# A change to a kernel

A Trainium2 kernel in raw Bass. Each change is traced through the code before it is run; then its result is given, and at the end why.

## The inputs

From the reference program:

~~~python
kernel_name = 'mk_flamingo_gated_d1_seqx_r4_2e12b6'
~~~

The reference program's inputs, by name, type and shape:

~~~text
x: float32 [2, 512, 256]
ctx_1024: float32 [2, 1024, 256]
mask_BxSxS2_bk1: bool [2, 512, 1024]
g_xattn: float32 [1]
g_ffn: float32 [1]
L0_xattn_Wq: float32 [256, 1024]
L0_xattn_Wk: float32 [256, 1024]
L0_xattn_Wv: float32 [256, 1024]
L0_xattn_Wo: float32 [1024, 256]
L0_xattn_bo: float32 [256]
L0_ffn_Wg: float32 [256, 8]
L0_ffn_bg: float32 [8]
L0_ffn_W1: float32 [8, 256, 256]
L0_ffn_b1: float32 [8, 256]
L0_ffn_W2: float32 [8, 256, 256]
L0_ffn_b2: float32 [8, 256]
~~~

## The kernel

This version passes the check below. Parts that the changes do not touch are left out, as marked.

~~~python
from contextlib import ExitStack
import math
import concourse.bass as bass
from concourse import mybir
ALU = mybir.AluOpType
ACT = mybir.ActivationFunctionType
AX = mybir.AxisListType
F32 = mybir.dt.float32
BF16 = mybir.dt.bfloat16
I32 = mybir.dt.int32
U8 = mybir.dt.uint8
U16 = mybir.dt.uint16
F32R = mybir.dt.float32r
P = 128
EPS = 1e-5
def flamingo_kernel(nc, x, ctx_in, mask, g_xattn, g_ffn, wq, wk, wv, wo, bo, wg, bg, w1, b1, w2, b2, out):
    B, N, D = x.shape
    S = ctx_in.shape[1]
    INNER = wq.shape[1]
    DH = 64
    H = INNER // DH
    E, _, I = w1.shape
    SCALE = DH ** -0.5
    BIG = 3.3e38
    DC = D // P
    IC = I // P
    QT = N // P
    TT = B * QT
    T = B * N
    CK = 256
    KT = CK // P
    NC = S // CK
    M = INNER // P
    PER = 2 * M
    UNITS = 1 + M // 2 + KT * INNER // 512
    UNITS_ACT = 1 + M // 2 + 2
    UNITS_DVE = M // 2 + 2
    NT = TT + E
    RW = D + 4
    MEAN, VAR, RSTD, TOKEN = D, D + 1, D + 2, D + 3
    NOWHERE = T
    sorted_rows = nc.dram_tensor("sorted_rows", [NT * P, RW], F32, kind="Internal").ap()
    with ExitStack() as stack:
        def sb(name, shape, dt=F32):
            return stack.enter_context(nc.sbuf_tensor(name, shape, dt))
        def sem(name):
            return stack.enter_context(nc.semaphore(name))
# ... lines 48 to 55 left out
        gate_in = sb("gate_in", [P, 2])
        gate = sb("gate", [P, 2])
        rows = sb("rows", [P, TT, RW])
        x_sb = rows[:, :, 0:D]
        mask_sb = sb("mask_sb", [P, TT, S], U8)
        ident = sb("ident", [P, P])
        ident_bf = sb("ident_bf", [P, P], BF16)
        ones = sb("ones", [P, P])
        before = sb("before", [P, P])
        e_before = sb("e_before", [P, E, E])
        tile_start = sb("tile_start", [P, TT])
        tile_no = sb("tile_no", [1, NT + 2])
        empty_row = sb("empty_row", [P, RW])
# ... lines 69 to 85 left out
        k_hi = sb("k_hi", [P, M, 2, CK], F32R)
        k_lo = sb("k_lo", [P, M, 2, CK], F32R)
        v_sb = sb("v_sb", [P, KT, INNER])
        maskneg = sb("maskneg", [P, QT, CK], BF16)
        probs = sb("probs", [P, 2, 2, 2, CK])
        pT = sb("pT", [P, 2, 2, KT, CK])
        ctxT = pT[:, 0, 0]
        xn = pT[:].rearrange("p a h k n -> p (a h k n)").rearrange("p (t d) -> p t d", d=D)
        cmax = sb("cmax", [P, 2, 2, 2])
        negm = sb("negm", [P, QT, H])
        lsum = sb("lsum", [P, QT, H])
        r_col = sb("r_col", [P, 2, 2, 2])
        rinv = sb("rinv", [P, 2, 2, 2, DH])
        rinv_b = sb("rinv_b", [P, 2, CK])
        negm_run = sb("negm_run", [P, QT, H])
# ... lines 101 to 115 left out
        def over_probs(shape, dt=F32):
            size = math.prod(shape[1:])
            part = routing[0:shape[0], routed[0]:routed[0] + size]
            routed[0] += size
            if dt != F32:
                part = part.bitcast(dt)
            if len(shape) == 2:
                return part
            return part.rearrange("p (a b) -> p a b", a=shape[1]) if len(shape) == 3 else part
# ... lines 125 to 129 left out
        earlier = over_probs([P, TT, E])
# ... lines 131 to 150 left out
        s_bank = [stack.enter_context(nc.psum_tensor(f"s_bank{i}", [P, 2, 512], F32)) for i in range(2)]
        one_bank = [stack.enter_context(nc.psum_tensor(f"bank{i}", [P, 512], F32)) for i in range(4)]
        bank = [s_bank[0][:, 0], s_bank[0][:, 1], s_bank[1][:, 0], s_bank[1][:, 1]] + [b[:] for b in one_bank]
        s_x = [sem(f"s_x{b}") for b in range(B)]
        s_wq = sem("s_wq")
        s_mask = [sem(f"s_mask{b}") for b in range(B)]
# ... lines 157 to 159 left out
        ident_ready = sem("ident_ready")
        pool_step = sem("pool_step")
# ... lines 162 to 173 left out
        xb_ready = sem("xb_ready")
        proj_ps = sem("proj_ps")
        proj_act = sem("proj_act")
        proj_dve = sem("proj_dve")
        mask_ready = sem("mask_ready")
        scores_ready = sem("scores_ready")
        cmax_done = sem("cmax_done")
        negm_ready = sem("negm_ready")
        probs_ready = sem("probs_ready")
        ptrans_ready = sem("ptrans_ready")
        pT_act = sem("pT_act")
        pT_dve = sem("pT_dve")
        r_col_ready = sem("r_col_ready")
# ... lines 187 to 197 left out
        attn_done = sem("attn_done")
# ... lines 199 to 235 left out
        def chunk_dst(u):
            if u == 0:
                return ctxT.rearrange("p c k -> p (c k)")
            v = u - 1 - M // 2
            half = INNER // 512
            return v_sb[:, v // half, (v % half) * 512:(v % half + 1) * 512]
        head_rows = [slice(r * DH, (r + 1) * DH) for r in range(2)]
        def k_parts(k, u, rows_of):
            for r in range(2):
                yield (k[head_rows[rows_of[r]], 2 * u - 2:2 * u, r, :],
                       bank[u % 4][head_rows[r], :].rearrange("p (m k) -> p m k", k=CK))
        block = stack.enter_context(nc.Block())
        @block.sync
        def _(sp):
            def load_x(b):
                sp.dma_start(x_sb[:, b * QT:(b + 1) * QT, :],
                             x[b].rearrange("(q p) d -> p q d", p=P)).then_inc(s_x[b], 16)
            def load_mask(b):
                sp.dma_start(mask_sb[:, b * QT:(b + 1) * QT, :],
                             mask[b].rearrange("(q p) k -> p q k", p=P)).then_inc(s_mask[b], 16)
            load_x(0)
            sp.dma_start(wq_sb[:], wq.rearrange("(c p) n -> p c n", p=P)).then_inc(s_wq, 16)
            load_mask(0)
            for b in range(1, B):
                load_x(b)
                load_mask(b)
            sp.dma_start(wk_sb, wk.rearrange("(c p) n -> p c n", p=P)).then_inc(s_wkv, 16)
            sp.dma_start(wv_sb, wv.rearrange("(c p) n -> p c n", p=P)).then_inc(s_wkv, 16)
            done = sp.alloc_register("sp_done")
            sp.reg_mov(done, 0)
            left = sp.alloc_register("sp_left")
            chunk = sp.alloc_register("sp_chunk")
            for b in range(B):
                sp.wait_ge(visit_ready, b + 1)
                sp.reg_mov(left, sp.value_load(visit[0:1, b * (NC + 2):b * (NC + 2) + 1], min_val=1, max_val=NC))
                sp.reg_mov(chunk, sp.value_load(visit[0:1, b * (NC + 2) + 1:b * (NC + 2) + 2], min_val=0,
                                                max_val=NC - 1))
                with sp.Fori(0, NC) as i:
                    with sp.If(sp.snap(left) > 0):
                        c = sp.snap(chunk, min_val=0, max_val=NC - 1)
                        n = sp.snap(done)
                        sp.wait_ge(proj_ps, n * UNITS + 1)
                        sp.dma_start(ctx_sb[:], ctx_in[b, bass.ds(c * CK, CK), :]
                                     .rearrange("(t p) d -> p t d", p=P)).then_inc(s_ctx, 16)
                        sp.reg_mov(chunk, sp.value_load(visit[0:1, bass.ds(i + (b * (NC + 2) + 2), 1)], min_val=0,
                                                        max_val=NC - 1))
                        sp.reg_add(done, done, 1)
                        sp.reg_add(left, left, -1)
                    with sp.Else():
                        sp.nop()
                if b == 0:
                    sp.dma_start(wo_sb[:], wo.rearrange("(m p) d -> p m d", p=P)).then_inc(s_wo, 16)
                    sp.wait_ge(empty_ready, 2)
                    sp.dma_start(sorted_rows.rearrange("(t p) r -> p t r", p=P),
                                 empty_row[:].unsqueeze(1).broadcast_to([P, NT, RW])).then_inc(s_empty, 16)
            sp.wait_ge(x2_ready, QT)
            sp.dma_start(b2_sb, b2.unsqueeze(0).broadcast_to([P, E, D])).then_inc(s_b2, 16)
            n = sp.snap(done)
            sp.wait_ge(proj_ps, n * UNITS + 1)
            sp.dma_start(w1_sb, w1.rearrange("e (c p) i -> p e c i", p=P)).then_inc(s_w1, 16)
            sp.wait_ge(attn_done, B)
            sp.dma_start(b1_sb, b1.unsqueeze(0).broadcast_to([P, E, I])).then_inc(s_b1, 16)
            sp.dma_start(w2_sb, w2.rearrange("e (c p) d -> p e c d", p=P)).then_inc(s_w2, 16)
            sp.wait_ge(s_sorted, 16 * TT)
            sp.dma_start(srow[:, 0:2, :], sorted_rows[0:2 * P, :].rearrange("(t p) r -> p t r", p=P))\
                .then_inc(s_rows, 16)
            with sp.Fori(1, NT // 2) as i:
                sp.wait_ge(s_rows, i * 16)
                sp.dma_start(srow[:, bass.ds(2 * i, 2), :],
                             sorted_rows[bass.ds(2 * i * P, 2 * P), :].rearrange("(t p) r -> p t r", p=P))\
                    .then_inc(s_rows, 16)
            sp.wait_ge(s_rows, 16 * (NT // 2))
        @block.gpsimd
        def _(pool):
            nc.gpsimd.memset(ident[:], 0.0).then_inc(pool_step, 1)
            nc.gpsimd.memset(ident_bf[:], 0.0).then_inc(pool_step, 1)
            nc.gpsimd.memset(eps[:], EPS).then_inc(ident_ready, 1)
            nc.gpsimd.memset(ones[:], 1.0).then_inc(ident_ready, 1)
            for e in range(E):
                nc.gpsimd.memset(first_w[:, e:e + 1], float(E - e)).then_inc(ident_ready, 1)
            pool.wait_ge(pool_step, 2)
            for m in (ident, ident_bf):
                nc.gpsimd.affine_select(out=m[:], in_=m[:], compare_op=ALU.not_equal, fill=1.0, base=0,
                                        pattern=[[-1, P]], channel_multiplier=1).then_inc(ident_ready, 1)
            nc.gpsimd.iota(rows[:, :, TOKEN:RW].rearrange("p t o -> p (t o)").bitcast(I32), pattern=[[P, TT]], base=0,
                           channel_multiplier=1)
            nc.gpsimd.iota(tile_start[:], pattern=[[P, TT]], base=0, channel_multiplier=0,
                           allow_small_or_imprecise_dtypes=True)
            nc.gpsimd.iota(tile_no[:], pattern=[[1, NT + 2]], base=0, channel_multiplier=0,
                           allow_small_or_imprecise_dtypes=True)
            nc.gpsimd.iota(e_before[:], pattern=[[-1, E], [1, E]], base=0, channel_multiplier=0,
                           allow_small_or_imprecise_dtypes=True)
            nc.gpsimd.memset(before[:], 1.0).then_inc(pool_step, 1)
            pool.wait_ge(pool_step, 3)
            nc.gpsimd.tensor_scalar(e_before[:], e_before[:], 0.0, None, ALU.is_lt)
            nc.gpsimd.affine_select(out=before[:], in_=before[:], compare_op=ALU.is_gt, fill=0.0, base=0,
                                    pattern=[[1, P]], channel_multiplier=-1).then_inc(route_const, 1)
            nc.gpsimd.memset(k_lo[:].bitcast(F32), 0.0).then_inc(zeroed, 1)
            nc.gpsimd.memset(empty_row[:, 0:TOKEN], 0.0).then_inc(empty_ready, 1)
            nc.gpsimd.memset(empty_row[:, TOKEN:RW].bitcast(I32), NOWHERE).then_inc(empty_ready, 1)
            pool.wait_ge(gate_ready, 1)
            pool.wait_ge(ln_ready, TT)
            nc.gpsimd.tensor_scalar(bo_sb[:], bo_sb[:], gate[:, 0:1], None, ALU.mult).then_inc(pool_step, 1)
            pool.wait_ge(pool_step, 4)
            nc.gpsimd.tensor_tensor(x_sb, x_sb, bo_sb[:].unsqueeze(1).broadcast_to([P, TT, D]),
                                    ALU.add).then_inc(xb_ready, 1)
            pool.wait_ge(s_b2, 16)
            nc.gpsimd.tensor_scalar(b2_sb, b2_sb, gate[:, 1:2], None, ALU.mult).then_inc(b2_ready, 1)
            pool.wait_ge(s_empty, 16)
            pool.wait_ge(place_ready, 1)
            for tt in range(TT):
                nc.gpsimd.indirect_dma_start(out=sorted_rows, in_=rows[:, tt, :], in_offset=None,
                                             out_offset=bass.IndirectOffsetOnAxis(ap=place[:, tt:tt + 1], axis=0))\
                    .then_inc(s_sorted, 16)
            out_rows = out.rearrange("b n d -> (b n) d")
            pool.wait_ge(table_ready, 1)
            written = pool.alloc_register("pool_written")
            pool.reg_mov(written, 0)
            used = pool.value_load(pairs[0:1, 0:1], min_val=TT // 2, max_val=NT // 2)
            for i in range(NT // 2):
                with pool.If(used > i):
                    for s in range(2 * i, 2 * i + 2):
                        pool.wait_ge(y_taken, s + 3)
                        nc.gpsimd.indirect_dma_start(out=out_rows, in_=srow[:, s, 0:D], in_offset=None,
                                                     out_offset=bass.IndirectOffsetOnAxis(
                                                         ap=srow[:, s, TOKEN:RW].bitcast(I32), axis=0),
                                                     bounds_check=T - 1, oob_is_err=False).then_inc(s_out, 16)
                    pool.reg_add(written, written, 32)
                with pool.Else():
                    pool.nop()
            pool.wait_ge(s_out, pool.snap(written))
        @block.scalar
        def _(act):
            act.dma_start(gate_in[:, 0:1], g_xattn.unsqueeze(0).broadcast_to([P, 1])).then_inc(s_small, 16)
            act.dma_start(gate_in[:, 1:2], g_ffn.unsqueeze(0).broadcast_to([P, 1])).then_inc(s_small, 16)
            act.dma_start(bo_sb[:], bo.unsqueeze(0).broadcast_to([P, D])).then_inc(s_small, 16)
            act.dma_start(bg_sb[:], bg.unsqueeze(0).broadcast_to([P, E])).then_inc(s_small, 16)
            act.dma_start(wg_sb[:], wg.rearrange("(c p) e -> p c e", p=P)).then_inc(s_small, 16)
            act.wait_ge(ident_ready, E + 4)
            nc.scalar.activation(warm[:], eps[:], ACT.Sqrt)
            def std1(b):
                act.wait_ge(var_ready, b + 1)
                nc.scalar.activation(std[:, b * QT:(b + 1) * QT],
                                     rows[:, b * QT:(b + 1) * QT, VAR:VAR + 1].rearrange("p t o -> p (t o)"), ACT.Sqrt,
                                     bias=eps[:]).then_inc(std_ready, 1)
            def std2(tt):
                act.wait_ge(var_ready, B + tt + 1)
                nc.scalar.activation(std[:, tt:tt + 1], rows[:, tt, VAR:VAR + 1], ACT.Sqrt,
                                     bias=eps[:]).then_inc(std_ready, 1)
            def take_xt2(tt):
                act.wait_ge(xt2_ps, tt + 1)
                nc.scalar.copy(xnT[:, :, tt * P:(tt + 1) * P],
                               bank[2 + tt % 2][:, 0:D].rearrange("p (c n) -> p c n", c=DC)).then_inc(xt2_sb, 1)
# ... lines 389 to 397 left out
            for b in range(B):
# ... lines 399 to 418 left out
                with act.Fori(0, NC) as i:
                    with act.If(act.snap(left) > 0):
# ... lines 421 to 431 left out
                        def take_v(u):
                            act.wait_ge(proj_ps, units + (u + 2))
                            nc.scalar.copy(chunk_dst(u), bank[u - 1]).then_inc(proj_act, 1)
                        take_v(1 + M // 2)
                        def take_pT(u):
                            act.wait_ge(ptrans_ready, g * 2 + (2 * u + 1))
                            act.wait_ge(o_ready, g + (max(u - 1, 0) + 1))
                            nc.scalar.copy(pT[:, u % 2, 0].rearrange("p t n -> p (t n)"), bank[4]).then_inc(pT_act, 1)
                        def take_rinv(u):
                            act.wait_ge(rinv_ps, g + (u + 1))
                            act.wait_ge(o_taken, g + (max(u - 1, 0) + 1))
                            nc.scalar.copy(rinv_b[:, u % 2, :], bank[7][:, 0:CK]).then_inc(rinv_taken, 1)
                        for u in range(PER):
                            m, j = u // 2, u % 2
                            act.wait_ge(negm_ready, g + (u + 1))
                            for i in range(2):
                                if i == 1 and u >= 1:
                                    take_pT(u - 1)
                                if i == 0 and u >= 2:
                                    act.wait_ge(ptrans_ready, g * 2 + 2 * (u - 1))
                                for h in range(2):
                                    col = negm[:, 2 * j + i, 2 * m + h:2 * m + h + 1]
                                    last = nc.scalar.activation(probs[:, u % 2, i, h, :],
                                                                s_bank[u % 2][:, i, h * CK:(h + 1) * CK], ACT.Exp,
                                                                bias=col, scale=SCALE,
                                                                accum_out=lsum[:, 2 * j + i, 2 * m + h:2 * m + h + 1])
                            last.then_inc(probs_ready, 1)
                            if u == 0:
                                take_v(3 + M // 2)
                            if u >= 1:
                                take_rinv(u - 1)
# ... lines 463 to 499 left out
        def _(dve):
# ... lines 501 to 503 left out
            def then(ins):
                steps[0] += 1
                ins.then_inc(dve_step, 1)
                dve.wait_ge(dve_step, steps[0])
            def variance(tiles):
                for t in tiles:
                    last = nc.vector.bn_stats(stats[:, t, :], x_sb[:, t, :])
                then(last)
                for t in tiles:
                    last = nc.vector.bn_aggr(rows[:, t, MEAN:MEAN + 2], stats[:, t, :])
                last.then_inc(var_ready, 1)
            def norm(a, z, dst, ready):
                stds[0] += 1
                dve.wait_ge(std_ready, stds[0])
                then(nc.vector.reciprocal(rows[:, a:z, RSTD:RSTD + 1].rearrange("p t o -> p (t o)"), std[:, a:z]))
                for t in range(a, z):
                    nc.vector.tensor_scalar(dst[:, t, :], x_sb[:, t, :], rows[:, t, MEAN:MEAN + 1],
                                            rows[:, t, RSTD:RSTD + 1], ALU.subtract, ALU.mult).then_inc(ready, 1)
            def take_q(b, m):
                dve.wait_ge(q_hi_ready, (b * M + m + 1) * 2)
                for h in range(2):
                    nc.vector.tensor_tensor(q_parts[head_rows[1 - h], m, h, :], bank[m % 4][head_rows[h], :],
                                            q_parts[head_rows[h], m, h, :].bitcast(F32), ALU.subtract)\
                        .then_inc(q_lo_ready, 1)
# ... lines 528 to 579 left out
            def route(b):
                half = slice(b * QT, (b + 1) * QT)
                shape = [P, QT, E]
                dve.wait_ge(logit_ps, b + 1)
                then(nc.vector.tensor_tensor(logits[:, half], bank[4 + b][:, 0:QT * E]
                                             .rearrange("p (t e) -> p t e", e=E),
                                             bg_sb[:].unsqueeze(1).broadcast_to(shape), ALU.add))
                then(nc.vector.tensor_reduce(lmax[:, half], logits[:, half], AX.X, ALU.max))
                then(nc.vector.tensor_tensor(ismax[:, half], logits[:, half],
                                             lmax[:, half].unsqueeze(2).broadcast_to(shape), ALU.is_equal))
                then(nc.vector.tensor_tensor(ismax[:, half], ismax[:, half],
                                             first_w[:].unsqueeze(1).broadcast_to(shape), ALU.mult))
                then(nc.vector.tensor_reduce(lmax[:, half], ismax[:, half], AX.X, ALU.max))
                then(nc.vector.tensor_tensor(onehot[:, half], ismax[:, half],
                                             lmax[:, half].unsqueeze(2).broadcast_to(shape), ALU.is_equal))
                if b == 0:
                    then(nc.vector.memset(earlier[:, 0, :], 0.0))
                    for tt in range(1, QT + 1):
                        then(nc.vector.tensor_tensor(earlier[:, tt, :], earlier[:, tt - 1, :], onehot[:, tt - 1, :],
                                                     ALU.add))
                else:
                    nc.vector.tensor_reduce(count, onehot.rearrange("p t e -> p e t"), AX.X, ALU.add)\
                        .then_inc(count_ready, 1)
            def after_attention(b):
                for tt in range(b * QT, (b + 1) * QT):
                    dve.wait_ge(wo_ready, tt + 1)
                    nc.vector.scalar_tensor_tensor(x_sb[:, tt, :], bank[6 + tt % 2][:, 0:D], gate[:, 0:1], x_sb[:, tt, :],
                                                   ALU.mult, ALU.add).then_inc(x2_ready, 1)
                    dve.wait_ge(x2_ready, tt + 1)
                    variance([tt])
                    norm(tt, tt + 1, xn2, xn2_ready)
                    if tt == QT + 1:
                        route(0)
            for b in range(B):
# ... lines 614 to 628 left out
                with dve.Fori(0, NC) as i:
                    with dve.If(dve.snap(left) > 0):
                        c = dve.snap(chunk, min_val=0, max_val=NC - 1)
                        n = dve.snap(done)
                        slot = dve.snap(dve.snap(later, min_val=0, max_val=1) * (B - b) + b, min_val=0, max_val=B)
                        units = n * UNITS
                        g = n * PER
                        dve.wait_ge(scores_ready, g + 1)
                        nc.vector.tensor_scalar(maskneg[:], mask_sb[:, b * QT:(b + 1) * QT, bass.ds(c * CK, CK)],
                                                -BIG, None, ALU.mult).then_inc(mask_ready, 1)
                        dve.reg_mov(chunk, dve.value_load(visit[0:1, bass.ds(i + (b * (NC + 2) + 2), 1)], min_val=0,
                                                        max_val=NC - 1))
                        for u in range(1, 1 + M // 2):
                            dve.wait_ge(proj_act, n * UNITS_ACT + (u + 1))
# ... lines 643 to 645 left out
                        def take_v(u):
                            dve.wait_ge(proj_ps, units + (u + 2))
                            nc.vector.tensor_copy(chunk_dst(u), bank[u - 1]).then_inc(proj_dve, 1)
                        def take_max(u):
                            m, j = u // 2, u % 2
                            dve.wait_ge(scores_ready, g + (u + 2))
                            nc.vector.tensor_reduce(cmax[:, u % 2], s_bank[u % 2][:].rearrange("p i (h k) -> p i h k", h=2),
                                                    AX.X, ALU.max).then_inc(cmax_done, 1)
                            dve.wait_ge(cmax_done, g + (u + 1))
                            nc.vector.tensor_scalar(negm[:, 2 * j:2 * j + 2, 2 * m:2 * m + 2], cmax[:, u % 2], -SCALE,
                                                    None, ALU.mult).then_inc(negm_ready, 1)
                        def take_sum(u):
                            m, j = u // 2, u % 2
                            dve.wait_ge(probs_ready, g + (u + 1))
                            nc.vector.reciprocal(r_col[:, u % 2], lsum[:, 2 * j:2 * j + 2, 2 * m:2 * m + 2])\
                                .then_inc(r_col_ready, 1)
                            dve.wait_ge(r_col_ready, g + (u + 1))
                            nc.vector.tensor_copy(rinv[:, u % 2], r_col[:, u % 2].unsqueeze(3)
                                                  .broadcast_to([P, 2, 2, DH]))\
                                .then_inc(rinv_ready, 1)
                        def take_pT(u):
                            dve.wait_ge(ptrans_ready, g * 2 + (2 * u + 2))
                            dve.wait_ge(o_ready, g + (max(u - 1, 0) + 1))
                            nc.vector.tensor_copy(pT[:, u % 2, 1].rearrange("p t n -> p (t n)"), bank[5]).then_inc(pT_dve, 1)
                        def take_o(u):
                            m, j = u // 2, u % 2
                            dve.wait_ge(o_ready, g + (u + 2))
                            dve.wait_ge(rinv_taken, g + (u + 1))
                            dst = oT[:].rearrange("p s m n -> p s (m n)")[:, bass.ds(slot, 1),
                                                                          m * N + j * CK:m * N + (j + 1) * CK]
                            nc.vector.tensor_tensor(dst.rearrange("p s n -> p (s n)"), bank[6][:, 0:CK], rinv_b[:, u % 2, :],
                                                    ALU.mult).then_inc(o_taken, 1)
                        take_v(2 + M // 2)
                        take_max(0)
                        take_v(4 + M // 2)
                        for u in range(PER):
                            if u + 1 < PER:
                                take_max(u + 1)
                            take_sum(u)
                            take_pT(u)
# ... lines 686 to 690 left out
                        with dve.If(dve.snap(later) > 0):
                            k = dve.snap(merges)
                            ks = k * 6
                            nc.vector.tensor_tensor(negm_new[:], negm_run[:], negm[:], ALU.min).then_inc(merge_step, 1)
                            dve.wait_ge(merge_step, ks + 1)
                            nc.vector.tensor_tensor(w_old[:], negm_new[:], negm_run[:], ALU.subtract)
                            nc.vector.tensor_tensor(w_new[:], negm_new[:], negm[:], ALU.subtract).then_inc(merge_arg, 1)
                            dve.wait_ge(merge_exp, k + 1)
                            nc.vector.tensor_copy(negm_run[:], negm_new[:])
                            nc.vector.tensor_tensor(w_old[:], w_old[:], l_run[:], ALU.mult)
                            nc.vector.tensor_tensor(w_new[:], w_new[:], lsum[:], ALU.mult).then_inc(merge_step, 1)
                            dve.wait_ge(merge_step, ks + 2)
                            nc.vector.tensor_tensor(l_run[:], w_old[:], w_new[:], ALU.add).then_inc(merge_step, 1)
                            dve.wait_ge(merge_step, ks + 3)
                            nc.vector.reciprocal(l_inv[:], l_run[:]).then_inc(merge_step, 1)
                            dve.wait_ge(merge_step, ks + 4)
                            nc.vector.tensor_tensor(w_old[:], w_old[:], l_inv[:], ALU.mult)
                            nc.vector.tensor_tensor(w_new[:], w_new[:], l_inv[:], ALU.mult).then_inc(merge_step, 1)
                            dve.wait_ge(merge_step, ks + 5)
                            def widen(m):
                                for a, w in enumerate((w_old, w_new)):
                                    last = nc.vector.tensor_copy(w_wide[:, m % 2, a], w[:, :, 2 * m:2 * m + 2]
                                                                 .unsqueeze(3).broadcast_to([P, QT, 2, DH]))
                                last.then_inc(merge_w, 1)
# ... lines 715 to 730 left out
                            nc.vector.tensor_copy(negm_run[:], negm[:])
                            nc.vector.tensor_copy(l_run[:], lsum[:]).then_inc(state_copied, 1)
                            dve.wait_ge(state_copied, b + 1)
                        dve.reg_mov(later, 1)
                    with dve.Else():
                        dve.nop()
                nc.vector.memset(cmax[:], 0.0).then_inc(attn_done, 1)
            after_attention(B - 1)
            route(1)
            for tt in range(QT + 1, TT):
                then(nc.vector.tensor_tensor(earlier[:, tt, :], earlier[:, tt - 1, :], onehot[:, tt - 1, :], ALU.add))
            dve.wait_ge(rank_ps, 1)
            then(nc.vector.tensor_tensor(fills, bank[4][:, E:2 * E].unsqueeze(2).broadcast_to([P, E, TT]),
# ... lines 744 to 766 left out
            def norm_pair(i):
                dve.wait_ge(s_rows, i * 16 + 16)
                for s in range(2):
                    row = srow[:, bass.ds(2 * i + s, 1), :].rearrange("p t r -> p (t r)")
                    nc.vector.tensor_scalar(sxn[:, s, :], row[:, 0:D], row[:, MEAN:MEAN + 1], row[:, RSTD:RSTD + 1],
                                            ALU.subtract, ALU.mult).then_inc(sxn_ready, 1)
            def take_sxT(i):
                for s in range(2):
                    dve.wait_ge(sxT_ps, 2 * i + (s + 1))
                    nc.vector.tensor_copy(sxT[:, s, :], bank[s][:, 0:D]).then_inc(sxT_ready, 1)
            next_experts = [dve.alloc_register(f"dve_expert{s}") for s in range(2)]
            def load_experts(i):
                code = dve.value_load(expert_code[0:1, bass.ds(i, 1)], min_val=0, max_val=E * E - 1)
                dve.reg_mov(next_experts[0], code % E)
                dve.reg_mov(next_experts[1], code // E)
            def expert_pair(i, more):
                with dve.If(dve.snap(left) > 0):
                    experts = [dve.snap(r, min_val=0, max_val=E - 1) for r in next_experts]
                    for s, e in enumerate(experts):
                        dve.wait_ge(h_ps, 2 * i + (s + 1))
                        nc.vector.tensor_tensor(h_pre[:, s, :], bank[2 + s][:, 0:I],
                                                b1_sb[:, bass.ds(e, 1), :].rearrange("p e i -> p (e i)"),
                                                ALU.add).then_inc(h_pre_ready, 1)
                    if more:
                        norm_pair(i + 1)
                    out_rows = [srow[:, bass.ds(2 * i + s, 1), :].rearrange("p t r -> p (t r)")[:, 0:D] for s in range(2)]
                    for row, e in zip(out_rows, experts):
                        nc.vector.tensor_tensor(row, row, b2_sb[:, bass.ds(e, 1), :].rearrange("p e d -> p (e d)"),
                                                ALU.add).then_inc(b2_added, 1)
                    if more:
                        take_sxT(i + 1)
                        load_experts(i + 1)
                    for s, row in enumerate(out_rows):
                        dve.wait_ge(b2_added, 2 * i + (s + 1))
                        dve.wait_ge(y_ps, 2 * i + (s + 3))
                        nc.vector.scalar_tensor_tensor(row, bank[6 + s][:, 0:D], gate[:, 1:2], row, ALU.mult,
                                                       ALU.add).then_inc(y_taken, 1)
                    dve.reg_add(left, left, -1)
                with dve.Else():
# ... lines 806 to 815 left out
        @block.tensor
        def _(pe):
            pe.sem_inc(proj_ps, 1)
            pe.sem_inc(scores_ready, 1)
            pe.sem_inc(o_ready, 1)
            pe.sem_inc(y_ps, 2)
            pe.wait_ge(ident_ready, E + 4)
            def xn_transposes(b):
                for i in range(QT):
                    pe.wait_ge(ln_ready, b * QT + i + 1)
                    for c in range(DC):
                        last = nc.tensor.transpose(bank[4 + c][:, i * P:(i + 1) * P],
                                                   xn[:, b * QT + i, c * P:(c + 1) * P], ident[:])
                        if i == QT - 1:
                            last.then_inc(pro_ps, 1)
            def visit_sum(b):
                pe.wait_ge(visit_part, b + 1)
                nc.tensor.matmul(bank[6 - b][0:1, 0:NC], ones[:, 0:1], visit_p[:, b, :], start=True, stop=True)\
                    .then_inc(visit_ps, 1)
# ... lines 835 to 843 left out
            def project_tile(tt):
                b, q = tt // QT, tt % QT
                if q >= 2:
                    pe.wait_ge(x2_ready, tt - 1)
                for m in range(M):
                    last = nc.tensor.matmul(bank[6 + tt % 2][:, 0:D], oT[:, b, m, q * P:(q + 1) * P], wo_sb[:, m, :],
                                            start=(m == 0), stop=(m == M - 1))
                last.then_inc(wo_ready, 1)
            def output_projection(b):
                pe.wait_ge(s_wo, 16)
                pe.wait_ge(attn_done, b + 1)
                for q in range(QT):
                    project_tile(b * QT + q)
                pe.wait_ge(x2_ready, (b + 1) * QT)
            def xn2_transposes(tt):
                pe.wait_ge(xn2_ready, tt + 1)
                if tt >= 2:
                    pe.wait_ge(xt2_sb, tt - 1)
                for c in range(DC):
                    last = nc.tensor.transpose(bank[2 + tt % 2][:, c * P:(c + 1) * P], xn2[:, tt, c * P:(c + 1) * P],
                                               ident[:])
                last.then_inc(xt2_ps, 1)
            def tile_logits(tt):
                pe.wait_ge(xt2_sb, tt + 1)
                for c in range(DC):
                    last = nc.tensor.matmul(bank[4 + tt // QT][:, (tt % QT) * E:(tt % QT + 1) * E], xnT[:, c, tt * P:(tt + 1) * P],
                                            wg_sb[:, c, :], start=(c == 0), stop=(c == DC - 1))
                return last
            for b in range(B):
# ... lines 873 to 892 left out
                with pe.Fori(0, NC) as i:
                    with pe.If(pe.snap(left) > 0):
# ... lines 895 to 914 left out
                        def project_v(units):
                            pe.wait_ge(o_taken, g + 1)
                            for u in units:
                                v = u - 1 - M // 2
                                t, half = v // (INNER // 512), v % (INNER // 512)
                                for c in range(DC):
                                    last = nc.tensor.matmul(bank[4 + v], ctxT[:, c, t * P:(t + 1) * P],
                                                            wv_sb[:, c, half * 512:(half + 1) * 512],
                                                            start=(c == 0), stop=(c == DC - 1))
                                last.then_inc(proj_ps, 1)
                        def scores(u):
                            if u >= 2:
                                pe.wait_ge(probs_ready, g + (u - 1))
                            m, j = u // 2, u % 2
                            for i in range(2):
                                q = 2 * j + i
                                s = s_bank[u % 2][:, i, :]
                                nc.tensor.matmul(s.rearrange("p (h k) -> p h k", h=2), ident_bf[:],
                                                 maskneg[:, q, :].unsqueeze(1).broadcast_to([P, 2, CK]),
                                                 start=True, stop=False)
                                for h in range(2):
                                    for k in (k_lo, k_hi):
                                        last = nc.tensor.matmul(s[:, h * CK:(h + 1) * CK],
                                                                q_parts[:, m, h, q * P:(q + 1) * P], k[:, m, h, :],
                                                                start=False, stop=(h == 1 and k is k_hi))
                            last.then_inc(scores_ready, 1)
                        def transposes(u):
                            pe.wait_ge(probs_ready, g + (u + 1))
                            if u >= 1:
                                pe.wait_ge(pT_act, g + u)
                                pe.wait_ge(pT_dve, g + u)
                            for h in range(2):
                                for t in range(KT):
                                    for i in range(2):
                                        last = nc.tensor.transpose(bank[4 + h][:, t * CK + i * P:t * CK + (i + 1) * P],
                                                                   probs[:, u % 2, i, h, t * P:(t + 1) * P], ident[:])
                                last.then_inc(ptrans_ready, 1)
# ... lines 952 to 967 left out
                                    last = nc.tensor.matmul(bank[6][h * DH:(h + 1) * DH, 0:CK],
                                                            v_sb[:, t, (2 * m + h) * DH:(2 * m + h + 1) * DH],
                                                            pT[:, u % 2, h, t, :], start=(t == 0), stop=(t == KT - 1))
                            last.then_inc(o_ready, 1)
                        project_v(range(1 + M // 2, 3 + M // 2))
                        pe.wait_ge(proj_dve, ud + M // 2)
                        pe.wait_ge(mask_ready, n + 1)
                        scores(0)
                        project_v(range(3 + M // 2, UNITS))
                        scores(1)
                        pe.wait_ge(proj_act, ua + UNITS_ACT)
                        pe.wait_ge(proj_dve, ud + UNITS_DVE)
                        for u in range(PER):
# ... lines 981 to 1007 left out
            for tt in range(QT):
                xn2_transposes(tt)
            pe.wait_ge(attn_done, B)
            project_tile(QT)
            for tt in range(QT):
# ... lines 1013 to 1025 left out
            nc.tensor.matmul(bank[4][:, 0:E], before[:], count, start=True, stop=True)
            nc.tensor.matmul(bank[4][:, E:2 * E], ones[:], count, start=True, stop=True).then_inc(rank_ps, 1)
            pe.wait_ge(s_w1, 16)
            pe.wait_ge(s_w2, 16)
# ... lines 1030 to 1032 left out
            def load_experts(i):
                code = pe.value_load(expert_code[0:1, bass.ds(i, 1)], min_val=0, max_val=E * E - 1)
                pe.reg_mov(next_experts[0], code % E)
                pe.reg_mov(next_experts[1], code // E)
            def pair_transposes(i):
                for s in range(2):
                    pe.wait_ge(sxn_ready, 2 * i + (s + 1))
                    for c in range(DC):
                        last = nc.tensor.transpose(bank[s][:, c * P:(c + 1) * P], sxn[:, s, c * P:(c + 1) * P], ident[:])
                    last.then_inc(sxT_ps, 1)
# ... lines 1043 to 1078 left out
_INS = ['x', 'ctx_1024', 'mask_BxSxS2_bk1', 'g_xattn', 'g_ffn', 'L0_xattn_Wq', 'L0_xattn_Wk', 'L0_xattn_Wv',
        'L0_xattn_Wo', 'L0_xattn_bo', 'L0_ffn_Wg', 'L0_ffn_bg', 'L0_ffn_W1', 'L0_ffn_b1', 'L0_ffn_W2', 'L0_ffn_b2']
def kernel(**inputs):
# ... lines 1082 to 1087 left out
    for name in _INS:
        a = _np.ascontiguousarray(inputs[name])
        arrays[f"in_{name}_dram"] = a
        args.append(nc.dram_tensor(f"in_{name}_dram", a.shape, _mybir.dt.from_np(a.dtype), kind="ExternalInput").ap())
    shape = inputs['x'].shape
    args.append(nc.dram_tensor("out_0_dram", shape, _mybir.dt.float32, kind="ExternalOutput").ap())
# ... lines 1094 to 1097 left out
~~~

## The check

Each version is built for the chip and then run in the instruction-level simulator with its race detector on. The run must end, and the outputs must be finite and agree with the reference within bounds. A version can fail by a data race, a semaphore race, a deadlock, NaN or inf, wrong values, a read of memory that it has not written, or a refusal by the build. The simulator fills memory that was never written with NaN and refuses most reads of bytes that still belong to an earlier tile.

## Change 1, to the kernel above

~~~diff
--- before.py
+++ after.py
@@ -22,6 +22,7 @@
     E, _, I = w1.shape
     SCALE = DH ** -0.5
     BIG = 3.3e38
+    LARGEST = 3.4e38
     DC = D // P
     IC = I // P
     QT = N // P
@@ -59,7 +60,6 @@
         x_sb = rows[:, :, 0:D]
         mask_sb = sb("mask_sb", [P, TT, S], U8)
         ident = sb("ident", [P, P])
-        ident_bf = sb("ident_bf", [P, P], BF16)
         ones = sb("ones", [P, P])
         before = sb("before", [P, P])
         e_before = sb("e_before", [P, E, E])
@@ -91,7 +91,7 @@
         pT = sb("pT", [P, 2, 2, KT, CK])
         ctxT = pT[:, 0, 0]
         xn = pT[:].rearrange("p a h k n -> p (a h k n)").rearrange("p (t d) -> p t d", d=D)
-        cmax = sb("cmax", [P, 2, 2, 2])
+        cmax = sb("cmax", [P, 1])
         negm = sb("negm", [P, QT, H])
         lsum = sb("lsum", [P, QT, H])
         r_col = sb("r_col", [P, 2, 2, 2])
@@ -177,7 +177,6 @@
         proj_dve = sem("proj_dve")
         mask_ready = sem("mask_ready")
         scores_ready = sem("scores_ready")
-        cmax_done = sem("cmax_done")
         negm_ready = sem("negm_ready")
         probs_ready = sem("probs_ready")
         ptrans_ready = sem("ptrans_ready")
@@ -308,15 +307,13 @@
         @block.gpsimd
         def _(pool):
             nc.gpsimd.memset(ident[:], 0.0).then_inc(pool_step, 1)
-            nc.gpsimd.memset(ident_bf[:], 0.0).then_inc(pool_step, 1)
             nc.gpsimd.memset(eps[:], EPS).then_inc(ident_ready, 1)
             nc.gpsimd.memset(ones[:], 1.0).then_inc(ident_ready, 1)
             for e in range(E):
                 nc.gpsimd.memset(first_w[:, e:e + 1], float(E - e)).then_inc(ident_ready, 1)
-            pool.wait_ge(pool_step, 2)
-            for m in (ident, ident_bf):
-                nc.gpsimd.affine_select(out=m[:], in_=m[:], compare_op=ALU.not_equal, fill=1.0, base=0,
-                                        pattern=[[-1, P]], channel_multiplier=1).then_inc(ident_ready, 1)
+            pool.wait_ge(pool_step, 1)
+            nc.gpsimd.affine_select(out=ident[:], in_=ident[:], compare_op=ALU.not_equal, fill=1.0, base=0,
+                                    pattern=[[-1, P]], channel_multiplier=1).then_inc(ident_ready, 1)
             nc.gpsimd.iota(rows[:, :, TOKEN:RW].rearrange("p t o -> p (t o)").bitcast(I32), pattern=[[P, TT]], base=0,
                            channel_multiplier=1)
             nc.gpsimd.iota(tile_start[:], pattern=[[P, TT]], base=0, channel_multiplier=0,
@@ -326,7 +323,7 @@
             nc.gpsimd.iota(e_before[:], pattern=[[-1, E], [1, E]], base=0, channel_multiplier=0,
                            allow_small_or_imprecise_dtypes=True)
             nc.gpsimd.memset(before[:], 1.0).then_inc(pool_step, 1)
-            pool.wait_ge(pool_step, 3)
+            pool.wait_ge(pool_step, 2)
             nc.gpsimd.tensor_scalar(e_before[:], e_before[:], 0.0, None, ALU.is_lt)
             nc.gpsimd.affine_select(out=before[:], in_=before[:], compare_op=ALU.is_gt, fill=0.0, base=0,
                                     pattern=[[1, P]], channel_multiplier=-1).then_inc(route_const, 1)
@@ -336,7 +333,7 @@
             pool.wait_ge(gate_ready, 1)
             pool.wait_ge(ln_ready, TT)
             nc.gpsimd.tensor_scalar(bo_sb[:], bo_sb[:], gate[:, 0:1], None, ALU.mult).then_inc(pool_step, 1)
-            pool.wait_ge(pool_step, 4)
+            pool.wait_ge(pool_step, 3)
             nc.gpsimd.tensor_tensor(x_sb, x_sb, bo_sb[:].unsqueeze(1).broadcast_to([P, TT, D]),
                                     ALU.add).then_inc(xb_ready, 1)
             pool.wait_ge(s_b2, 16)
@@ -371,7 +368,7 @@
             act.dma_start(bo_sb[:], bo.unsqueeze(0).broadcast_to([P, D])).then_inc(s_small, 16)
             act.dma_start(bg_sb[:], bg.unsqueeze(0).broadcast_to([P, E])).then_inc(s_small, 16)
             act.dma_start(wg_sb[:], wg.rearrange("(c p) e -> p c e", p=P)).then_inc(s_small, 16)
-            act.wait_ge(ident_ready, E + 4)
+            act.wait_ge(ident_ready, E + 3)
             nc.scalar.activation(warm[:], eps[:], ACT.Sqrt)
             def std1(b):
                 act.wait_ge(var_ready, b + 1)
@@ -443,17 +440,17 @@
                             nc.scalar.copy(rinv_b[:, u % 2, :], bank[7][:, 0:CK]).then_inc(rinv_taken, 1)
                         for u in range(PER):
                             m, j = u // 2, u % 2
-                            act.wait_ge(negm_ready, g + (u + 1))
                             for i in range(2):
                                 if i == 1 and u >= 1:
                                     take_pT(u - 1)
                                 if i == 0 and u >= 2:
                                     act.wait_ge(ptrans_ready, g * 2 + 2 * (u - 1))
                                 for h in range(2):
+                                    act.wait_ge(negm_ready, 4 * g + (4 * u + 2 * i + h + 1))
                                     col = negm[:, 2 * j + i, 2 * m + h:2 * m + h + 1]
                                     last = nc.scalar.activation(probs[:, u % 2, i, h, :],
                                                                 s_bank[u % 2][:, i, h * CK:(h + 1) * CK], ACT.Exp,
-                                                                bias=col, scale=SCALE,
+                                                                bias=col, scale=-1.0,
                                                                 accum_out=lsum[:, 2 * j + i, 2 * m + h:2 * m + h + 1])
                             last.then_inc(probs_ready, 1)
                             if u == 0:
@@ -633,7 +630,6 @@
                         slot = dve.snap(dve.snap(later, min_val=0, max_val=1) * (B - b) + b, min_val=0, max_val=B)
                         units = n * UNITS
                         g = n * PER
-                        dve.wait_ge(scores_ready, g + 1)
                         nc.vector.tensor_scalar(maskneg[:], mask_sb[:, b * QT:(b + 1) * QT, bass.ds(c * CK, CK)],
                                                 -BIG, None, ALU.mult).then_inc(mask_ready, 1)
                         dve.reg_mov(chunk, dve.value_load(visit[0:1, bass.ds(i + (b * (NC + 2) + 2), 1)], min_val=0,
@@ -649,11 +645,14 @@
                         def take_max(u):
                             m, j = u // 2, u % 2
                             dve.wait_ge(scores_ready, g + (u + 2))
-                            nc.vector.tensor_reduce(cmax[:, u % 2], s_bank[u % 2][:].rearrange("p i (h k) -> p i h k", h=2),
-                                                    AX.X, ALU.max).then_inc(cmax_done, 1)
-                            dve.wait_ge(cmax_done, g + (u + 1))
-                            nc.vector.tensor_scalar(negm[:, 2 * j:2 * j + 2, 2 * m:2 * m + 2], cmax[:, u % 2], -SCALE,
-                                                    None, ALU.mult).then_inc(negm_ready, 1)
+                            dve.wait_ge(s_mask[b], 16)
+                            for i in range(2):
+                                q = 2 * j + i
+                                for h in range(2):
+                                    part = s_bank[u % 2][:, i, h * CK:(h + 1) * CK]
+                                    nc.vector.tensor_tensor_reduce(part, part, maskneg[:, q, :], -SCALE, LARGEST, ALU.add,
+                                                                   ALU.min, negm[:, q, 2 * m + h:2 * m + h + 1])\
+                                        .then_inc(negm_ready, 1)
                         def take_sum(u):
                             m, j = u // 2, u % 2
                             dve.wait_ge(probs_ready, g + (u + 1))
@@ -676,6 +675,7 @@
                             nc.vector.tensor_tensor(dst.rearrange("p s n -> p (s n)"), bank[6][:, 0:CK], rinv_b[:, u % 2, :],
                                                     ALU.mult).then_inc(o_taken, 1)
                         take_v(2 + M // 2)
+                        dve.wait_ge(mask_ready, n + 1)
                         take_max(0)
                         take_v(4 + M // 2)
                         for u in range(PER):
@@ -819,7 +819,7 @@
             pe.sem_inc(scores_ready, 1)
             pe.sem_inc(o_ready, 1)
             pe.sem_inc(y_ps, 2)
-            pe.wait_ge(ident_ready, E + 4)
+            pe.wait_ge(ident_ready, E + 3)
             def xn_transposes(b):
                 for i in range(QT):
                     pe.wait_ge(ln_ready, b * QT + i + 1)
@@ -929,14 +929,12 @@
                             for i in range(2):
                                 q = 2 * j + i
                                 s = s_bank[u % 2][:, i, :]
-                                nc.tensor.matmul(s.rearrange("p (h k) -> p h k", h=2), ident_bf[:],
-                                                 maskneg[:, q, :].unsqueeze(1).broadcast_to([P, 2, CK]),
-                                                 start=True, stop=False)
                                 for h in range(2):
                                     for k in (k_lo, k_hi):
                                         last = nc.tensor.matmul(s[:, h * CK:(h + 1) * CK],
                                                                 q_parts[:, m, h, q * P:(q + 1) * P], k[:, m, h, :],
-                                                                start=False, stop=(h == 1 and k is k_hi))
+                                                                start=(h == 0 and k is k_lo),
+                                                                stop=(h == 1 and k is k_hi))
                             last.then_inc(scores_ready, 1)
                         def transposes(u):
                             pe.wait_ge(probs_ready, g + (u + 1))
@@ -971,7 +969,6 @@
                             last.then_inc(o_ready, 1)
                         project_v(range(1 + M // 2, 3 + M // 2))
                         pe.wait_ge(proj_dve, ud + M // 2)
-                        pe.wait_ge(mask_ready, n + 1)
                         scores(0)
                         project_v(range(3 + M // 2, UNITS))
                         scores(1)
~~~

### Trace

1. The diff, in order.
- `LARGEST = 3.4e38` is added. `ident_bf` is removed (tensor, memset, affine_select). `cmax` shrinks to `[P, 1]`. `cmax_done` is removed.
- GpSimd: `pool_step` waits go from 2, 3, 4 to 1, 2, 3. `ident_ready` loses one increment; ACT and PE wait for `E + 3`.
- ACT: the wait on `negm_ready` moves inside the `h` loop with value `4 * g + (4 * u + 2 * i + h + 1)`, and the Exp scale becomes -1.0.
- DVE: the `scores_ready` wait before `maskneg` goes. `take_max` becomes four `tensor_tensor_reduce` calls in place on `s_bank`, writing `negm`. Waits on `s_mask[b]` and `mask_ready` are added.
- PE: the mask matmul goes, `start` moves to the first product, and the `mask_ready` wait goes.

2. Counts on GpSimd. `pool_step` increments are now: ident memset 1, `before` memset 2, `bo_sb` scaling 3. The waits 1, 2, 3 follow these. `ident_ready` gets eps 1, ones 1, `first_w` E, ident 1, which is E + 3. Both waiters match.

3. Names removed. `cmax` is printed only in the old `take_max` and in `nc.vector.memset(cmax[:], 0.0).then_inc(attn_done, 1)`; a `[P, 1]` target is enough there. `ident_bf` was used only by the removed matmul. No printed line keeps a dead name.

4. PSUM bits with the mask matmul gone. `s` is 512 fp32, one whole bank. For u=0, i=0: h=0 with `k_lo` has start=True, clears the bank's bits and writes columns 0:256. h=0 with `k_hi` adds. h=1 with `k_lo` has start=False and finds columns 256:512 clear, so it overwrites; `k_hi` then adds. The Trainium skill's PSUM page gives this idiom of one `first_mm` and disjoint columns. The sums are right and nothing stale enters.

5. Arithmetic. `tensor_tensor_reduce` is read as out = (s + mask) * -SCALE, with min started at LARGEST. SCALE is 0.125. A visible score of 8 becomes -1; a masked one becomes about 3.3e38 * 0.125 = 4.1e37. The minimum equals -SCALE * max, the old `negm`. Exp then takes -1.0 * part + negm = SCALE * s - SCALE * max. A fully masked row gives exp(0) = 1, as before. s - 3.3e38 stays below the fp32 limit and 3.4e38 is itself finite. No overflow arises.

6. Operand legality. The operation has one PSUM tensor (`part`) and one SBUF tensor (`maskneg`), inside the limit of one PSUM input. The PSUM write is fp32. The scalar accumulator goes to SBUF `negm`. Input and output cover identical addresses, element by element, and PSUM excludes the 2-port modes. The positional signature is not printed, and the Trainium skill does not say; the order (scale, initial, op0, op1, accumulator) is coherent.

7. Is `maskneg` safe without `scores_ready`? Its reader is now DVE itself. The last read in chunk n is `take_max(PER - 1)`, earlier on DVE's in-order queue than chunk n+1's write, with many waits between, such as `probs_ready` through `take_sum`. That last wait requires ACT to have waited for the fourth increment of the unit, so the reads have completed. The fresh write is read only after `dve.wait_ge(mask_ready, n + 1)`. At n=0 the value is 1, from DVE's single increment per chunk. Closed. For the mask load, the removed wait was met at n=0 by `pe.sem_inc(scores_ready, 1)`, so it never ordered the DMA there; the lines that compute the visit list are partly left out.

8. `negm_ready` counts. M=8 follows from four V units beside bank indices 4 to 7 (KT=2, INNER=1024), so PER=16. Chunk 0, u=0 gives 1..4; u=7 gives 29..32; u=15 gives 61..64. Chunk 1 has g=16, so 4g=64, and its first wait is 65. Only DVE increments. No wait can be met by a wrong increment, and DVE never waits for ACT within a unit's four reductions, so no cycle arises.

9. PE reuse of the score banks. `scores(u)` for u>=2 waits for `probs_ready` at g+u-1, the Exp set of u-2. Those Exps waited for all four reductions of u-2, so DVE's writes are complete before PE overwrites. DVE waits for `scores_ready` g+u+2 before touching the bank. This pairing holds.

10. Do ACT and DVE share a bank while both are active? Unit 0, i=0: `s_bank[0][:, 0, 0:256]` and `s_bank[0][:, 0, 256:512]` are halves of one 2 KiB bank, `bank[0]`, on all 128 partitions. DVE issues the reduction for h=0 with increment to 1, then at once the reduction for h=1, with no wait between. ACT waits only for `negm_ready` >= 1 and starts an Exp that reads columns 0:256. At that time DVE reads and writes columns 256:512 of the same bank, and its increment to 2 is not yet awaited by ACT.

11. Does anything close that overlap? ACT's wait for 2 stands after its first Exp is issued. DVE waits for nothing from ACT between h=0 and h=1. At i=1, value 3 starts ACT on `bank[1]` while the fourth reduction works on `bank[1]`; for u>=1 `take_pT(u - 1)` stands in front and may delay ACT, but it orders nothing against the fourth reduction. At u=7 the values are 29 and 31, with `bank[2]` and `bank[3]`; the last unit gives 61 and 63. The bytes are disjoint, so the value is unaffected by ordering, yet the PSUM page of the Trainium skill says that any two engines on the same bank and quadrant at once raise `PSUM_COLLISION`, even on disjoint columns. The old code's single wait followed both old readers of the unit's banks, so ACT never entered a bank DVE still held. The other printed pairs keep separate banks: ACT on 4 and 7, DVE on 5 and 6.

12. Weighing. Arithmetic, counts, bits and reuse all hold. The one fault is the unordered access of ACT and DVE to one bank, met first in chunk 0, unit 0, on `bank[0]`, where DVE goes straight from one half to the other while ACT is released. It is expected to be reported as a PSUM bank conflict. The remaining doubt is whether the detector works by bank or only by bytes; by bytes alone the version would probably pass.

Verdict before the run: it fails with a data race (chance of passing: 24 in 100).

### Result

The version failed with a data race.

~~~text
PsumBankConflict: PSUM bank conflict (core 0): Activation READ(s_bank0) and the earlier DVE WRITE(s_bank0) both use PSUM bank 0, partitions 0-31, and nothing orders them: the earlier instruction is DVE instruction #70 and engine Activation is only synchronized with DVE instructions through #69.
Prior Instruction I-1867 : DVE TENSOR_TENSOR_REDUCE_ADD_MIN out=[dt.float32@s_bank0_set+256:[[1024, 128], [1, 256]], dt.float32@negm_set+1:[[64, 128], [1, 1]]] in=[dt.float32@s_bank0_set+256:[[1024, 128], [1, 256]], dt.bfloat16@maskneg_set:[[1024, 128], [1, 256]], 340000000000000000000000000000000000000, -0.125] isa_opcode=174 verify=True op_name=TENSOR_TENSOR_REDUCE_ADD_MIN rd1_en=True subdim=0 shape=CustomDveShape.TTSS imm2=0.0 row=1 perf_max=0 stateful=False 
Current Instruction I-544 : ACT Activation wait:S[negm_ready]>=R[Activation_tmp_541] out=[dt.float32@probs_set:[[2048, 128], [1, 256]], dt.float32@lsum_set:[[64, 128], [1, 1]]] in=[dt.float32@s_bank0_set:[[1024, 128], [1, 256]], dt.float32@negm_set:[[64, 128], [1, 1]], -1, 0] func=ActivationFunctionType.Exp 
~~~

## Trying a fix

Steps 10 and 11 found it: I-544 is ACT's first Exp, on `s_bank0` columns 0:256, released after DVE #69. I-1867 is DVE #70, writing columns 256:512 of the same bank 0. The repair has to make ACT await both reductions of a bank.

~~~diff
--- before.py
+++ after.py
@@ -446,6 +446,6 @@
                                 if i == 0 and u >= 2:
                                     act.wait_ge(ptrans_ready, g * 2 + 2 * (u - 1))
+                                act.wait_ge(negm_ready, 4 * g + (4 * u + 2 * i + 2))
                                 for h in range(2):
-                                    act.wait_ge(negm_ready, 4 * g + (4 * u + 2 * i + h + 1))
                                     col = negm[:, 2 * j + i, 2 * m + h:2 * m + h + 1]
                                     last = nc.scalar.activation(probs[:, u % 2, i, h, :],
~~~

At `i` = 0 ACT waits for counts 2, 6, 10 and so on, at `i` = 1 for 4, 8, 12, so each Exp follows both DVE writes to its bank. DVE may still work on the unit's other bank, which is separate. The unit's last wait covers all four increments, so PE's reuse keeps its order, and DVE awaits nothing from ACT between reductions, so no cycle arises. The remaining risk is a second fault among the left-out lines. Chance of passing: 88 in 100.

The patched version passed the check.

The run confirms that a wait for both halves of a bank satisfies the detector; the patched version was not run on a chip. It cures the fault. What it gives up is the overlap of an Exp with the reduction of the other half of its bank, which was the hazard; the change is otherwise kept. `dve.wait_ge(s_mask[b], 16)` stands after the read of `mask_sb`, so it cannot guard it; the load's order likely rests on left-out lines. The try's "DVE awaits nothing from ACT between reductions" holds within one unit's four reductions; from one unit to the next, `take_sum` waits for `probs_ready`.

## Why change 1 failed

The rule that decides the case is that PSUM is ordered between engines by bank and quadrant, not by bytes. It comes from the message and from the Trainium skill's PSUM page, which measures ScalarE against VectorE on disjoint columns of one bank and quadrant as a collision, with colliding reads mostly wrong. A write that collides only with a read landed intact there, so the reads are at risk in this pair. A chip is harmed whenever the two overlap in time.

Before the change, one `tensor_reduce` read both banks of the unit, and `negm_ready` rose only after the `cmax_done` wait, so ACT entered behind it.

The trace in hindsight. The forecast was right, and steps 10 and 11 decided it.
Step 11 is false in "both old readers of the unit's banks": one old DVE instruction, the `tensor_reduce`, read them; the `tensor_scalar` read `cmax`. It is also false in "ACT on 4 and 7, DVE on 5 and 6": with M = 8, `take_v(3 + M // 2)` has ACT copy `bank[6]` and `take_v(4 + M // 2)` has DVE copy `bank[7]`. Its "so the value is unaffected by ordering" is false for a chip, where colliding reads mostly get wrong data though the columns are disjoint.
The result settles step 12's doubt, since the detector goes by bank. Step 6's guess at the signature is borne out: the printed instruction shows ADD, MIN and both constants, and the patched version passed with the same call. Step 7 left the visit list's ordering of the mask load open on left-out lines; the patched version passed with that order unchanged.

To carry over. When one instruction over a PSUM bank is split into several with an increment each, check that another engine that uses the same bank and quadrant is released only after the last piece that touches them, since disjoint columns of one bank and quadrant still collide.
